# A change to a kernel

A Trainium2 kernel in raw Bass. Each change is traced through the code before it is run; then its result is given, and at the end why.

## The inputs

The reference program's inputs, by name, type and shape:

~~~text
x: float32 [16, 128, 256]
ctx_2048: float32 [16, 128, 256]
g_xattn: float32 [1]
g_ffn: float32 [1]
L0_xattn_gamma: float32 []
L0_ffn_gate_w: float32 [256, 768]
L0_ffn_up_w: float32 [256, 768]
L0_ffn_down_w: float32 [768, 256]
L0_ffn_gate_scale: float32 [768]
L0_ffn_up_scale: float32 [768]
L0_ffn_down_scale: float32 [256]
~~~

## The kernel

This version passes the check below.

~~~python
import concourse.bass as bass
from concourse import mybir
from contextlib import ExitStack
NB = 16
D = 128
L = 256
NH = 8
DH = D // NH
P = 128
LT = L // P
NPART = 3
GB = P // DH
NG = NB // GB
HH = NH // 2
NPROD = 6
RUNS = [(0, 3, 0), (3, 2, 1), (5, 1, 2)]
KS = DH * NPROD
SAVES = [(0, 0, 8), (1, 0, 4), (1, 4, 8), (2, 0, 8), (3, 0, 8)]
MAXROWS = 2
RING = 4
QUAD = 4
SLOTW = 32
I = 768
IT = I // P
HT = L // P
CH = 4
NCH = NB // CH
TOK = CH * P
EPS = 1e-5
E4M3_MIN_EXP = 2.0 ** -6
E4M3_MAGIC = 1.5 * 2.0 ** 20
def build(nc, x, ctx, g_xattn, g_ffn, gamma, gate_w, up_w, down_w, gate_scale, up_scale, down_scale, out):
    f32, f32r, bf16, f16, u32 = (mybir.dt.float32, mybir.dt.float32r, mybir.dt.bfloat16,
                                 mybir.dt.float16, mybir.dt.uint32)
    ALU = mybir.AluOpType
    ACT = mybir.ActivationFunctionType
    AX = mybir.AxisListType
    es = ExitStack()
    with es:
        def sb(name, shape, dt=f32):
            return es.enter_context(nc.sbuf_tensor(name, shape, dt))
        def sem(name):
            return es.enter_context(nc.semaphore(name))
        def sems(name, n=RING):
            return [sem(f"{name}{j}") for j in range(n)]
        parts_scr = nc.dram_tensor("parts_scr", (2, NB, DH, NPART, NH, L), bf16, kind="Internal").ap()
        u_scr = nc.dram_tensor("u_scr", (NB, QUAD, P // QUAD, 2, L), f32, kind="Internal").ap()
        r_scr = nc.dram_tensor("r_scr", (NB, 2, QUAD, L), f32, kind="Internal").ap()
        ident = sb("ident", [P, P])
        x_sb = sb("x_sb", [P, NG * NH, L])
        c_sb = sb("c_sb", [P, NG * NH, L])
        xn = sb("xn", [P, NH, L])
        rest = sb("rest", [P, HH, L])
        parts = sb("parts", [P, 2, NPART, NH, L], bf16)
        ctx_t = sb("ctx_t", [P, RING, L])
        st = sb("st", [P, RING, 2, NH, L], bf16)
        q_st, k_st = st[:, :, 0], st[:, :, 1]
        neg_max = sb("neg_max", [P, 2, QUAD * LT])
        max_t = sb("max_t", [QUAD * LT, 2, MAXROWS, P], bf16)
        p_t = sb("p_t", [P, 2, NH, LT * L])
        rest_v = p_t[:, 1, 0:2, :].rearrange("p a l -> p (a l)").rearrange("p (h l) -> p h l", h=HH)
        v_t = sb("v_t", [P, 2, LT, NH, SLOTW])
        u_sb = sb("u_sb", [P, 2, 2, L])
        s_sp = sb("s_sp", [P, GB * NH * L // P])
        r_sp = sb("r_sp", [P, GB * NH * L // P])
        u_n, r_n = c_sb[:, 0:NH, :], c_sb[:, NH:2 * NH, :]
        stats = sb("stats", [P, NB, 6])
        mv = sb("mv", [P, NB, 2])
        veps = sb("veps", [P, NB])
        rstd = sb("rstd", [P, NB])
        mhalf = sb("mhalf", [P, NB])
        gates = sb("gates", [P, 3])
        tanhs = sb("tanhs", [P, 2])
        c_att = sb("c_att", [P, 1])
        gs = sb("gs", [P, IT])
        us = sb("us", [P, IT])
        gs_half = sb("gs_half", [P, IT])
        gus = sb("gus", [P, IT])
        ds_row = sb("ds_row", [P, L])
        w_all = sb("w_all", [P, 3, HT * I])
        held = parts[:].rearrange("p m c h l -> p (m c h l)")
        x_t = held[:, 0:NCH * 2 * HT * TOK].bitcast(f16).rearrange("p (c a t n) -> p c a t n", c=NCH, a=2, t=HT)
        w_exp = held[:, held.shape[1] - 3 * 2 * HT * I:].bitcast(f32).rearrange("p (m n) -> p m n", m=3)
        w_gu = sb("w_gu", [P, 2, HT * I], f16)
        wg, wu = (w_gu[:, m].rearrange("p (t n) -> p t n", t=HT) for m in range(2))
        wd = sb("wd", [P, IT, L], f32r)
        def as_parts(ap):
            return ap.bitcast(bf16).rearrange("p (c h l) -> p c h l", c=NPART, h=HH)
        q_parts, k_parts = ([parts[:, m, :, 0:HH], parts[:, m, :, HH:NH]] for m in range(2))
        k_parts += [as_parts(w_all[:, n]) for n in range(2)]
        q_parts += [as_parts(w_all[:, 2]), as_parts(w_gu[:].rearrange("p m n -> p (m n)"))]
        xn2 = xn[:, 0:CH, :]
        th, ga, fu = (p_t[:, 0, 2 * m:2 * m + 2, :] for m in range(3))
        f_hi = sb("f_hi", [P, IT, TOK], f32r)
        f_lo = sb("f_lo", [P, IT, TOK], f32r)
        yo, o_sb = p_t[:, 1, 0:2, :], p_t[:, 1, 2:4, :]
        zeros = sb("zeros", [1, TOK], f16)
        ps = es.enter_context(nc.psum_tensor("ps", [P, 8, 512], f32))
        PS_S, PS_ST, PS_U, PS_M = 0, 4, 6, 7
        NSB, NTB = 4, 2
        PS_GU, PS_T, PS_Y = 0, 4, 6
        PS_T0 = 2
        WD = 2
        x_in = sems("x_in", 2 * NG)
        c_in = sems("c_in", 2 * NG)
        ctx_in = sems("ctx_in")
        gates_in = sem("gates_in")
        scales_in = sem("scales_in")
        w_in = sems("w_in", 3)
        consts = sem("consts")
        ones_set = sem("ones_set")
        veps_ok = sem("veps_ok")
        rstd_ok = sem("rstd_ok")
        tanh_ok = sem("tanh_ok")
        coef_ok = sem("coef_ok")
        xn_ok = sem("xn_ok")
        q_split = sem("q_split")
        q_hi = sem("q_hi")
        q_rest = sem("q_rest")
        q_last = sem("q_last")
        k_hi = sem("k_hi")
        k_rest = sem("k_rest")
        k_split = sem("k_split")
        scr_out = sems("scr_out", len(SAVES))
        q_in = sems("q_in")
        k_in = sems("k_in")
        k_first = sem("k_first")
        mx_in = [sems(f"mx_in{q}_") for q in range(2)]
        s_ok = sem("s_ok")
        max_ok = sem("max_ok")
        mt_ok = sem("mt_ok")
        mt_hi = sem("mt_hi")
        mt_split = sem("mt_split")
        st_ok = sem("st_ok")
        exp_ok = sem("exp_ok")
        vt_ok = sem("vt_ok")
        vt_sb = sem("vt_sb")
        pv_ok = sem("pv_ok")
        u_ok = sem("u_ok")
        u_out = sems("u_out")
        u_in = sems("u_in", NG)
        sum_in = sems("sum_in", NG)
        rec_ok = sem("rec_ok")
        rec_out = sems("rec_out", NG)
        rec_in = sems("rec_in", NG)
        att_ok = sem("att_ok")
        x1_ok = sem("x1_ok")
        dve = sem("dve_order")
        pool_o = sem("pool_order")
        taken = sems("taken", 2)
        w_exp_ok = sem("w_exp_ok")
        w_and = sem("w_and")
        w_sum = sem("w_sum")
        w_ok = sem("w_ok")
        v2_ok = sem("v2_ok")
        r2_ok = sem("r2_ok")
        n2_ok = sem("n2_ok")
        t_ok = sem("t_ok")
        hi_ok = sem("hi_ok")
        lo_ok = sem("lo_ok")
        gu_ok = sem("gu_ok")
        th_ok = sem("th_ok")
        fu_ok = sem("fu_ok")
        fh_ok = sem("fh_ok")
        fl_ok = sem("fl_ok")
        y_ok = sem("y_ok")
        o_ok = sem("o_ok")
        out_ok = sem("out_ok")
        n2_stats = sem("n2_stats")
        n2_aggr = sem("n2_aggr")
        ga_ok = sem("ga_ok")
        yo_ok = sem("yo_ok")
        block = es.enter_context(nc.Block())
        def load_half(eng, src, dst, done, n):
            g = n // 2
            for h in range(HH * (n % 2), HH * (n % 2 + 1)):
                eng.dma_start(dst[:, NH * g + h, :], src[GB * g:GB * (g + 1), DH * h:DH * (h + 1), :]
                              ).then_inc(done[n], 16)
        def load_stack(eng, b, s, m, done):
            for c, count, part in RUNS:
                first_part, nparts = (0, count) if m else (part, 1)
                src = parts_scr[m, bass.ds(b, 1), :, first_part:first_part + nparts].rearrange(
                    "a d c h l -> (a c) d (h l)")
                if nparts < count:
                    src = src.broadcast_to([count, DH, NH * L])
                eng.dma_start(st[DH * c:DH * (c + count), s, m].rearrange("p h l -> p (h l)"), src
                              ).then_inc(done, 16)
        STACK = 16 * len(RUNS)
        def slot_free(eng, i, k):
            if has(i, k, -1):
                eng.wait_ge(st_ok, NH * (RING * i + k))
        def saved(eng, i, k):
            if first(i):
                for n in {0: (2,), 3: (3, 4)}.get(k, ()):
                    eng.wait_ge(scr_out[n], 32)
        def has(i, k, off):
            return not isinstance(i, int) or 0 <= RING * i + k + off < NB
        def apart(eng, which):
            eng.sem_inc(taken[which], 1)
        def first(i):
            return isinstance(i, int) and i == 0
        def final(i):
            return isinstance(i, int) and i == NB // RING - 1
        def rs(i, k, off):
            return i + (k + off) // RING, (k + off) % RING
        def steps(eng, step):
            for k in range(RING):
                step(0, k)
            with eng.Fori(1, NB // RING - 1) as i:
                for k in range(RING):
                    step(i, k)
            for k in range(RING):
                step(NB // RING - 1, k)
            step(NB // RING, 0)
        @block.sync
        def _(sp):
            def load_ctx(b, slot):
                sp.dma_start(ctx_t[:, slot, :], ctx[bass.ds(b, 1)].rearrange("a p l -> (a p) l")
                             ).then_inc(ctx_in[slot], 16)
            def save(n):
                half, b0, b1 = SAVES[n]
                g, h = half // 2, HH * (half % 2)
                for m, src, done, count in ((0, q_parts[half], *((q_last, 1) if half == 3 else (q_split, half + 1))),
                                            (1, k_parts[half], k_split, half + 1)):
                    sp.wait_ge(done, count)
                    dst = parts_scr[m, GB * g + b0:GB * g + b1, :, :, h:h + HH, :].rearrange(
                        "b d c h l -> (b d) c (h l)")
                    sp.dma_start(dst, src[DH * b0:DH * b1].rearrange("p c h l -> p c (h l)")).then_inc(scr_out[n], 16)
            def load_maxima(i, k, off, quad):
                r, s = rs(i, k, off)
                sp.wait_ge(mt_split, 2 * (RING * r + s) + quad + 1)
                for part in range(MAXROWS):
                    dst = q_st[KS + part:KS + part + 1, s, QUAD * quad:QUAD * (quad + 1)]
                    sp.dma_start(dst.rearrange("p h l -> p (h l)"),
                                 max_t[:, quad, part, :]).then_inc(mx_in[quad][s], 16)
            load_half(sp, x, x_sb, x_in, 0)
            load_half(sp, ctx, c_sb, c_in, 1)
            load_half(sp, x, x_sb, x_in, 1)
            load_ctx(0, 0)
            for dst, src in ((gates[:, 0:1], g_xattn), (gates[:, 1:2], g_ffn), (gates[:, 2:3], gamma)):
                sp.dma_start(dst, src.rearrange("(a c) -> a c", c=1).broadcast_to([P, 1])).then_inc(gates_in, 16)
            load_half(sp, ctx, c_sb, c_in, 2)
            load_half(sp, x, x_sb, x_in, 2)
            save(0)
            load_half(sp, ctx, c_sb, c_in, 3)
            save(1)
            load_half(sp, x, x_sb, x_in, 3)
            for n in range(2):
                sp.wait_ge(scr_out[n], 32)
            load_stack(sp, 0, 0, 0, q_in[0])
            load_stack(sp, 0, 0, 1, k_first)
            save(2)
            for b in (1, 2):
                load_stack(sp, b, b, 0, q_in[b])
            load_ctx(1, 1)
            save(3)
            load_maxima(0, 0, 0, 0)
            load_maxima(0, 0, 0, 1)
            for b in range(2, RING):
                load_ctx(b, b)
            def load_sums(g):
                for b in range(GB * g, GB * (g + 1)):
                    sp.wait_ge(u_out[b % RING], 16 * (b // RING + 1))
                for half in range(2):
                    sp.dma_start(s_sp[64 * half:64 * (half + 1), :], u_scr[GB * g:GB * (g + 1), :, 0, half, :]
                                 ).then_inc(sum_in[g], 16)
            def load_heads(g, half):
                if half == 0:
                    if g:
                        sp.wait_ge(x1_ok, 2)
                    else:
                        sp.wait_ge(k_split, 2 * NG)
                for j in range(QUAD):
                    sp.dma_start(u_n[:, QUAD * half + j, :], u_scr[GB * g:GB * (g + 1), j, 1:1 + DH, half, :]
                                 ).then_inc(u_in[g], 16)
            def save_reciprocals(g):
                sp.wait_ge(rec_ok, g + 1)
                for half in range(2):
                    sp.dma_start(r_scr[GB * g:GB * (g + 1), half].rearrange("b j l -> b (j l)"),
                                 r_sp[64 * half:64 * (half + 1), :]).then_inc(rec_out[g], 16)
            def load_reciprocals(g):
                sp.wait_ge(rec_out[g], 32)
                src = r_scr[GB * g:GB * (g + 1)].rearrange("b f j l -> b (f j l)")
                src = src.rearrange("b (a n) -> b a n", a=1).broadcast_to([GB, DH, NH * L])
                sp.dma_start(r_n.rearrange("p h l -> p (h l)"), src).then_inc(rec_in[g], 16)
            def step(i, k):
                b = RING * i + k
                if has(i, k, 1):
                    load_maxima(i, k, 1, 0)
                if has(i, k, -1):
                    r, s = rs(i, k, -1)
                    sp.wait_ge(u_ok, b)
                    sp.dma_start(u_scr[bass.ds(b - 1, 1)].rearrange("a j r f l -> (a j r) (f l)"),
                                 u_sb[:, s % 2].rearrange("p f l -> p (f l)")).then_inc(u_out[s], 16)
                if has(i, k, 4):
                    sp.wait_ge(vt_ok, b + 1)
                    load_ctx(b + 4, k)
                if has(i, k, 3):
                    slot_free(sp, i, k)
                    load_stack(sp, b + 3, (k + 3) % RING, 0, q_in[(k + 3) % RING])
                if has(i, k, 1):
                    load_maxima(i, k, 1, 1)
                if first(i) and k == 0:
                    save(4)
                saved(sp, i, k)
                if final(i) and k == 0:
                    load_sums(0)
                    load_heads(0, 0)
                if final(i) and k == 1:
                    save_reciprocals(0)
                    load_heads(0, 1)
                    load_reciprocals(0)
            steps(sp, step)
            load_sums(1)
            load_heads(1, 0)
            save_reciprocals(1)
            load_heads(1, 1)
            load_reciprocals(1)
            def store(c, g, h):
                sp.wait_ge(o_ok, c + 1)
                for q in range(CH):
                    src = o_sb.rearrange("p a n -> p (a n)")[:, L * q:L * (q + 1)]
                    sp.dma_start(out[GB * g:GB * (g + 1), DH * (h + q):DH * (h + q + 1), :], src).then_inc(out_ok, 16)
            for c in range(NCH):
                store(c, c * CH // NH, c * CH % NH)
            sp.wait_ge(out_ok, 16 * NB)
        @block.gpsimd
        def _(pool):
            n_pool = [0]
            def link(ins):
                n_pool[0] += 1
                ins.then_inc(pool_o, 1)
                pool.wait_ge(pool_o, n_pool[0])
            load_half(pool, ctx, c_sb, c_in, 0)
            link(nc.gpsimd.memset(v_t[:].rearrange("p a t h c -> p (a t h c)"), 0.0))
            nc.gpsimd.memset(v_t[:].rearrange("p a t h c -> p (a t h) c")[:, :, 0:1], 1.0).then_inc(consts, 1)
            link(nc.gpsimd.memset(ident[:], 0.0))
            nc.gpsimd.affine_select(out=ident[:], in_=ident[:], compare_op=ALU.not_equal, fill=1.0, base=0,
                                    pattern=[[-1, P]], channel_multiplier=1).then_inc(consts, 1)
            nc.gpsimd.memset(mhalf[:], -0.5).then_inc(consts, 1)
            nc.gpsimd.memset(zeros[:], 0.0).then_inc(consts, 1)
            pool.wait_ge(consts, 4)
            def rstd_half(n):
                pool.wait_ge(veps_ok, n + 1)
                at = slice(HH * n, HH * (n + 1))
                nc.gpsimd.tensor_tensor(rstd[:, at], veps[:, at], mhalf[:, at], ALU.pow).then_inc(rstd_ok, 1)
            def heads(n):
                return slice(HH * (n % 2), HH * (n % 2 + 1))
            def flat(ap):
                return ap.rearrange("p h l -> p (h l)")
            def k_low(n):
                k, part = flat(c_sb[:, HH * n:HH * (n + 1), :]), k_parts[n]
                pool.wait_ge(k_hi, 2 * n + 1)
                pool.wait_ge(c_in[n], 16 * HH)
                if n:
                    pool.wait_ge(k_split, n)
                nc.gpsimd.tensor_tensor(flat(rest[:]), k, flat(part[:, 0]), ALU.subtract).then_inc(k_rest, 1)
                if n < 3:
                    rstd_half(n)
                pool.wait_ge(k_hi, 2 * n + 2)
                nc.gpsimd.tensor_tensor(flat(part[:, 2]), flat(rest[:]), flat(part[:, 1]),
                                        ALU.subtract).then_inc(k_split, 1)
            for n in range(2 * NG):
                k_low(n)
            for n in range(2):
                pool.wait_ge(scr_out[n], 32)
            for b in (1, 2):
                load_stack(pool, b, b, 1, k_in[b])
            rstd_half(3)
            pool.wait_ge(q_hi, 1)
            pool.wait_ge(k_split, 2 * NG)
            part = q_parts[3]
            nc.gpsimd.tensor_tensor(flat(rest[:]), flat(xn[:, heads(3), :]), flat(part[:, 0]),
                                    ALU.subtract).then_inc(q_rest, 1)
            pool.wait_ge(q_hi, 2)
            nc.gpsimd.tensor_tensor(flat(part[:, 2]), flat(rest[:]), flat(part[:, 1]),
                                    ALU.subtract).then_inc(q_last, 1)
            def rounded(m):
                raw, exp = (a[:, bass.ds(m, 1), :].rearrange("p a n -> p (a n)") for a in (w_all, w_exp))
                to = wd[:].rearrange("p t n -> p (t n)")
                if m is not WD:
                    to = w_gu[:, bass.ds(m, 1), :].rearrange("p a n -> p (a n)")
                pool.wait_ge(w_exp_ok, m + 1)
                nc.gpsimd.tensor_tensor(raw, raw, exp, ALU.add).then_inc(w_sum, 1)
                pool.wait_ge(w_sum, m + 1)
                nc.gpsimd.tensor_tensor(to, raw, exp, ALU.subtract).then_inc(w_ok, 1)
            def attention(g, n):
                pool.wait_ge(u_in[g], 128)
                pool.wait_ge(rec_in[g], 16)
                u = flat(u_n[:, heads(n), :])
                nc.gpsimd.tensor_tensor(u, u, flat(r_n[:, heads(n), :]), ALU.mult).then_inc(att_ok, 1)
            def rstd_chunk(c):
                pool.wait_ge(v2_ok, CH * (c + 1))
                nc.gpsimd.tensor_tensor(rstd[:, bass.ds(CH * c, CH)], veps[:, bass.ds(CH * c, CH)],
                                        mhalf[:, 0:CH], ALU.pow).then_inc(r2_ok, 1)
            def load_weight(m, w):
                src = w.rearrange("(t p) n -> p t n", p=P)
                pool.dma_start(w_all[:, m].rearrange("p (t n) -> p t n", t=src.shape[1]), src).then_inc(w_in[m], 16)
            def step(i, k):
                b = RING * i + k
                if has(i, k, 3):
                    slot_free(pool, i, k)
                    load_stack(pool, b + 3, (k + 3) % RING, 1, k_in[(k + 3) % RING])
                saved(pool, i, k)
                if first(i) and k == 3:
                    load_weight(0, gate_w)
                    load_weight(1, up_w)
                if final(i):
                    if k == 0:
                        load_weight(WD, down_w)
                        for dst, src in ((gs, gate_scale), (us, up_scale)):
                            pool.dma_start(dst[:], src.rearrange("(t p) -> p t", p=P),
                                           allow_slow_non_contiguous=True).then_inc(scales_in, 16)
                        pool.dma_start(ds_row[:], down_scale.rearrange("(a c) -> a c", a=1).broadcast_to([P, L])
                                       ).then_inc(scales_in, 16)
                if not isinstance(i, int) and k == 1:
                    rounded(i - 1)
                if final(i) and k == 1:
                    rounded(WD)
                if final(i) and k == 2:
                    attention(0, 0)
                    attention(0, 1)
                    rstd_chunk(0)
            steps(pool, step)
            def result(c):
                pool.wait_ge(yo_ok, c + 1)
                if not isinstance(c, int) or c > 0:
                    pool.wait_ge(out_ok, 16 * CH * c)
                x1 = x_sb[:, bass.ds(CH * c, CH), :].rearrange("p h l -> p (h l)")
                nc.gpsimd.tensor_tensor(o_sb.rearrange("p a n -> p (a n)"), yo.rearrange("p a n -> p (a n)"), x1,
                                        ALU.add).then_inc(o_ok, 1)
            def chunk(c, start, last):
                for it in range(IT):
                    n = IT * c + it
                    pool.wait_ge(fh_ok, n + 1)
                    nc.gpsimd.tensor_tensor(f_lo[:, it, :], fu[:, it % 2, :], f_hi[:, it, :].bitcast(f32),
                                            ALU.subtract).then_inc(fl_ok, 1)
                    if it == 0 and not last:
                        rstd_chunk(c + 1)
                    if it == 3 and not start:
                        result(c - 1)
                    if it >= 4 and start:
                        attention(1, it - 4)
            chunk(0, True, False)
            with pool.Fori(1, NCH - 1) as c:
                chunk(c, False, False)
            chunk(NCH - 1, False, True)
            result(NCH - 1)
        @block.scalar
        def _(act):
            for n in range(2 * NG):
                at, part = slice(HH * n, HH * (n + 1)), k_parts[n]
                act.wait_ge(c_in[n], 16 * HH)
                nc.scalar.copy(part[:, 0], c_sb[:, at, :]).then_inc(k_hi, 1)
                act.wait_ge(k_rest, n + 1)
                nc.scalar.copy(part[:, 1], rest[:]).then_inc(k_hi, 1)
            act.wait_ge(gates_in, 48)
            nc.scalar.activation(tanhs[:], gates[:, 0:2], ACT.Tanh).then_inc(tanh_ok, 1)
            def v_out(i, k, off):
                r, s = rs(i, k, off)
                b = RING * r + s
                act.wait_ge(vt_ok, b + 1)
                act.wait_ge(consts, 4)
                if has(i, k, off - 2):
                    act.wait_ge(pv_ok, b - 1)
                src = ps[:, PS_M, 0:LT * P].rearrange("p (t h d) -> p t h d", t=LT, h=NH)
                nc.scalar.copy(v_t[:, s % 2, :, :, 1:1 + DH], src).then_inc(vt_sb, 1)
            v_out(0, 0, 0)
            part = q_parts[3]
            act.wait_ge(xn_ok, NH * NG)
            nc.scalar.copy(part[:, 0], xn[:, HH:NH, :]).then_inc(q_hi, 1)
            act.wait_ge(q_rest, 1)
            nc.scalar.copy(part[:, 1], rest[:]).then_inc(q_hi, 1)
            def step(i, k):
                b = RING * i + k
                for h in range(NH):
                    if has(i, k, 0):
                        act.wait_ge(st_ok, NH * b + h + 1)
                        if h == 0 and has(i, k, -2):
                            act.wait_ge(pv_ok, b - 1)
                        nc.scalar.activation(p_t[:, k % 2, h, :], ps[:, PS_ST + h % NTB, :], ACT.Exp,
                                             scale=DH ** -0.5).then_inc(exp_ok, 1)
                    if h == 3 and has(i, k, -1):
                        r, s = rs(i, k, -1)
                        act.wait_ge(pv_ok, b)
                        if has(i, k, -3):
                            r3, s3 = rs(i, k, -3)
                            act.wait_ge(u_out[s3], 16 * (r3 + 1))
                        nc.scalar.copy(u_sb[:, s % 2].rearrange("p f l -> p (f l)"), ps[:, PS_U, :]).then_inc(u_ok, 1)
                    if h == 4 and has(i, k, 1):
                        v_out(i, k, 1)
            steps(act, step)
            def chunk_high(c, bank=PS_T):
                act.wait_ge(t_ok, c + 1)
                nc.scalar.copy(x_t[:, bass.ds(c, 1), 0].rearrange("p c t n -> p (c t) n"),
                               ps[:, bank:bank + HT, :]).then_inc(hi_ok, 1)
            def gate_tanh(n, it, start):
                act.wait_ge(gu_ok, n + 1)
                if not start:
                    act.wait_ge(ga_ok, n - 1)
                nc.scalar.activation(th[:, it % 2, :], ps[:, PS_GU + 2 * (it % 2), :], ACT.Tanh,
                                     scale=gs_half[:, it:it + 1]).then_inc(th_ok, 1)
            def fused_high(n, it):
                act.wait_ge(fu_ok, n + 1)
                nc.scalar.copy(f_hi[:, it, :], fu[:, it % 2, :]).then_inc(fh_ok, 1)
            def chunk(c, start, last):
                for it in range(IT):
                    n = IT * c + it
                    gate_tanh(n, it, start and it < 2)
                    if it > 0 or not start:
                        fused_high(n - 1, (it - 1) % IT)
                    if it == 4 and not last:
                        chunk_high(c + 1)
            chunk_high(0, PS_T0)
            act.wait_ge(coef_ok, 1)
            chunk(0, True, False)
            with act.Fori(1, NCH - 1) as c:
                chunk(c, False, False)
            chunk(NCH - 1, False, True)
            fused_high(IT * NCH - 1, IT - 1)
        @block.vector
        def _(v):
            n_dve = [0]
            def link(ins):
                n_dve[0] += 1
                ins.then_inc(dve, 1)
                v.wait_ge(dve, n_dve[0])
            def stats_half(n):
                tiles = range(HH * n, HH * (n + 1))
                v.wait_ge(x_in[n], 16 * HH)
                for t in tiles:
                    last = nc.vector.bn_stats(stats[:, t, :], x_sb[:, t, :])
                link(last)
                for t in tiles:
                    last = nc.vector.bn_aggr(mv[:, t, :], stats[:, t, :])
                link(last)
                at = slice(HH * n, HH * (n + 1))
                nc.vector.tensor_scalar(veps[:, at], mv[:, at, 1], EPS, None, ALU.add).then_inc(veps_ok, 1)
            def normalise_half(n):
                v.wait_ge(rstd_ok, n + 1)
                if n >= 2:
                    v.wait_ge(q_split, n - 1)
                for t in range(HH * n, HH * (n + 1)):
                    nc.vector.tensor_scalar(xn[:, t % NH, :], x_sb[:, t, :], mv[:, t, 0:1], rstd[:, t:t + 1],
                                            ALU.subtract, ALU.mult).then_inc(xn_ok, 1)
            def split_half(n):
                at = slice(HH * (n % 2), HH * (n % 2 + 1))
                part = q_parts[n]
                v.wait_ge(xn_ok, HH * (n + 1))
                if n:
                    v.wait_ge(q_split, n)
                link(nc.vector.tensor_copy(part[:, 0], xn[:, at, :]))
                link(nc.vector.tensor_tensor(rest_v, xn[:, at, :], part[:, 0], ALU.subtract))
                link(nc.vector.tensor_copy(part[:, 1], rest_v))
                nc.vector.tensor_tensor(part[:, 2], rest_v, part[:, 1], ALU.subtract).then_inc(q_split, 1)
            nc.vector.memset(st[KS:KS + 32, :, 1].rearrange("p s h l -> p s (h l)").bitcast(u32), 0x3F803F80
                             ).then_inc(ones_set, 1)
            stats_half(0)
            normalise_half(0)
            stats_half(1)
            split_half(0)
            normalise_half(1)
            split_half(1)
            stats_half(2)
            normalise_half(2)
            split_half(2)
            v.wait_ge(tanh_ok, 1)
            link(nc.vector.tensor_tensor(c_att[:], tanhs[:, 0:1], gates[:, 2:3], ALU.mult))
            def coefficients():
                v.wait_ge(scales_in, 48)
                nc.vector.tensor_scalar(ds_row[:], ds_row[:], tanhs[:, 1:2], None, ALU.mult)
                nc.vector.tensor_scalar(gs_half[:], gs[:], 0.5, None, ALU.mult).then_inc(coef_ok, 1)
                v.wait_ge(coef_ok, 1)
                link(nc.vector.tensor_tensor(gus[:], gs_half[:], us[:], ALU.mult))
            def reduce_max(n, before, h, quad):
                v.wait_ge(s_ok, n + 1)
                if h == 0 and before is not None:
                    v.wait_ge(mt_ok, before)
                nc.vector.tensor_reduce(neg_max[:, quad, LT * h:LT * (h + 1)],
                                        ps[:, PS_S + h, :].rearrange("p (t l) -> p t l", t=LT),
                                        axis=AX.X, op=ALU.max, negate=True).then_inc(max_ok, 1)
            def split_max(i, k, off, quad):
                r, s = rs(i, k, off)
                b = RING * r + s
                v.wait_ge(mt_ok, 2 * b + quad + 1)
                if has(i, k, off - 1):
                    r1, s1 = rs(i, k, off - 1)
                    v.wait_ge(mx_in[quad][s1], 32 * (r1 + 1))
                src = ps[0:QUAD * LT, PS_M, 0:P]
                nc.vector.tensor_copy(max_t[:, quad, 0, :], src).then_inc(mt_hi, 1)
                v.wait_ge(mt_hi, 2 * b + quad + 1)
                nc.vector.tensor_tensor(max_t[:, quad, 1, :], src, max_t[:, quad, 0, :],
                                        ALU.subtract).then_inc(mt_split, 1)
            for idx in range(8):
                reduce_max(idx, None, idx % 4, idx // 4)
                if idx == 5:
                    split_max(0, 0, 0, 0)
            stats_half(3)
            normalise_half(3)
            for idx in range(8, 12):
                reduce_max(idx, 1, idx % 4, 0)
                if idx == 9:
                    split_max(0, 0, 0, 1)
            def step(i, k):
                b = RING * i + k
                for n in range(8):
                    if has(i, k, 1 if n < 4 else 2):
                        reduce_max(8 * b + 12 + n, 2 * b + 2 + n // 4, n % 4, 1 if n < 4 else 0)
                    if n == 1 and has(i, k, 1):
                        split_max(i, k, 1, 0)
                    if n == 6 and has(i, k, 1):
                        split_max(i, k, 1, 1)
            def binades(m):
                raw, exp = (a[:, bass.ds(m, 1), :].rearrange("p a n -> p (a n)") for a in (w_all, w_exp))
                for n in (WD,) if m is WD else range(WD):
                    v.wait_ge(w_in[n], 16)
                nc.vector.tensor_scalar(exp.bitcast(u32), raw.bitcast(u32), 0x7F800000, None,
                                        ALU.bitwise_and).then_inc(w_and, 1)
                v.wait_ge(w_and, m + 1)
                nc.vector.tensor_scalar(exp, exp, E4M3_MIN_EXP, E4M3_MAGIC, ALU.max, ALU.mult).then_inc(w_exp_ok, 1)
            def reciprocals(g):
                v.wait_ge(sum_in[g], 32)
                if g:
                    v.wait_ge(rec_out[g - 1], 32)
                nc.vector.reciprocal(r_sp[:], s_sp[:]).then_inc(rec_ok, 1)
            def add_attention(g, n):
                v.wait_ge(att_ok, 2 * g + n + 1)
                at = slice(HH * n, HH * (n + 1))
                xh = x_sb[:, NH * g + HH * n:NH * g + HH * (n + 1), :].rearrange("p h l -> p (h l)")
                nc.vector.scalar_tensor_tensor(xh, u_n[:, at, :].rearrange("p h l -> p (h l)"), c_att[:, 0:1], xh,
                                               ALU.mult, ALU.add).then_inc(x1_ok, 1)
            def norm_chunk(c):
                v.wait_ge(x1_ok, c + 1)
                for q in range(CH):
                    t = CH * c + q
                    nc.vector.bn_stats(stats[:, q, :], x_sb[:, bass.ds(t, 1), :].rearrange("p a l -> p (a l)")
                                       ).then_inc(n2_stats, 1)
                for q in range(CH):
                    v.wait_ge(n2_stats, CH * c + q + 1)
                    apart(v, 1)
                    nc.vector.bn_aggr(mv[:, q, :], stats[:, q, :]).then_inc(n2_aggr, 1)
                v.wait_ge(n2_aggr, CH * c + CH)
                nc.vector.tensor_scalar(veps[:, bass.ds(CH * c, CH)], mv[:, 0:CH, 1], EPS, None,
                                        ALU.add).then_inc(v2_ok, CH)
            def norm_apply(c):
                v.wait_ge(r2_ok, c + 1)
                if not isinstance(c, int) or c > 0:
                    v.wait_ge(t_ok, c)
                for q in range(CH):
                    t = CH * c + q
                    nc.vector.tensor_scalar(xn2[:, q, :], x_sb[:, bass.ds(t, 1), :].rearrange("p a l -> p (a l)"),
                                            mv[:, q, 0:1], rstd[:, bass.ds(t, 1)],
                                            ALU.subtract, ALU.mult).then_inc(n2_ok, 1)
            def chunk_low(c, bank=PS_T):
                v.wait_ge(hi_ok, c + 1)
                hi, lo = (x_t[:, bass.ds(c, 1), part].rearrange("p c t n -> p (c t) n") for part in range(2))
                nc.vector.tensor_tensor(lo, ps[:, bank:bank + HT, :], hi, ALU.subtract).then_inc(lo_ok, 1)
            def step_v(i, k):
                if not isinstance(i, int) and k == 1:
                    binades(i - 1)
                if final(i):
                    if k == 1:
                        binades(WD)
                        coefficients()
                    if k == 2:
                        reciprocals(0)
                    if k == 3:
                        add_attention(0, 0)
                        norm_chunk(0)
                        norm_apply(0)
                        add_attention(0, 1)
                step(i, k)
            steps(v, step_v)
            chunk_low(0, PS_T0)
            def scale_out(c):
                v.wait_ge(y_ok, c + 1)
                if not isinstance(c, int) or c > 0:
                    v.wait_ge(o_ok, c)
                nc.vector.tensor_tensor(yo.rearrange("p a (b l) -> p a b l", b=2),
                                        ps[:, PS_Y:PS_Y + 2, :].rearrange("p a (b l) -> p a b l", b=2),
                                        ds_row[:].rearrange("p (a b l) -> p a b l", a=1, b=1).broadcast_to([P, 2, 2, L]),
                                        ALU.mult).then_inc(yo_ok, 1)
            def chunk(c, start, last):
                for it in range(IT):
                    n = IT * c + it
                    v.wait_ge(th_ok, n + 1)
                    nc.vector.scalar_tensor_tensor(ga[:, it % 2, :], th[:, it % 2, :], 1.0,
                                                   ps[:, PS_GU + 2 * (it % 2), :], ALU.add, ALU.mult).then_inc(ga_ok, 1)
                    v.wait_ge(ga_ok, n + 1)
                    if it >= 2 or not start:
                        v.wait_ge(fl_ok, n - 1)
                    nc.vector.scalar_tensor_tensor(fu[:, it % 2, :], ps[:, PS_GU + 2 * (it % 2) + 1, :],
                                                   gus[:, it:it + 1], ga[:, it % 2, :],
                                                   ALU.mult, ALU.mult).then_inc(fu_ok, 1)
                    if it == 0 and not last:
                        norm_chunk(c + 1)
                    if start and it == 1:
                        reciprocals(1)
                    if it == 2 and not start:
                        scale_out(c - 1)
                    if it == 3 and not last:
                        norm_apply(c + 1)
                    if it == 4 and not last:
                        chunk_low(c + 1)
                    if start and it == 5:
                        add_attention(1, 0)
                        add_attention(1, 1)
            chunk(0, True, False)
            with v.Fori(1, NCH - 1) as c:
                chunk(c, False, False)
            chunk(NCH - 1, False, True)
            scale_out(NCH - 1)
        @block.tensor
        def _(pe):
            def scores(idx, r, s, h):
                if not isinstance(idx, int) or idx >= NSB:
                    pe.wait_ge(max_ok, idx - NSB + 1)
                for t in range(LT):
                    last = nc.tensor.matmul(ps[:, PS_S + h % NSB, L * t:L * (t + 1)],
                                            q_st[0:KS, s, h, P * t:P * (t + 1)], k_st[0:KS, s, h, :],
                                            start=True, stop=True)
                last.then_inc(s_ok, 1)
            def scores_t(i, k, h):
                b = RING * i + k
                if h % QUAD == 0:
                    pe.wait_ge(mx_in[h // QUAD][k], 32 * (i + 1))
                if h >= NTB or has(i, k, -1):
                    pe.wait_ge(exp_ok, NH * b + h - NTB + 1)
                for t in range(LT):
                    last = nc.tensor.matmul(ps[:, PS_ST + h % NTB, L * t:L * (t + 1)],
                                            k_st[0:KS + MAXROWS, k, h, P * t:P * (t + 1)],
                                            q_st[0:KS + MAXROWS, k, h, :], start=True, stop=True)
                last.then_inc(st_ok, 1)
            def transpose_max(i, k, off, quad):
                r, s = rs(i, k, off)
                b = RING * r + s
                pe.wait_ge(max_ok, 8 * b + 4 * (quad + 1))
                if quad == 0:
                    if has(i, k, off - 1):
                        pe.wait_ge(mt_split, 2 * b)
                    pe.wait_ge(vt_sb, b if has(i, k, off - 1) else 1)
                else:
                    pe.wait_ge(mt_split, 2 * b + 1)
                    pe.wait_ge(vt_sb, b + 1)
                nc.tensor.transpose(ps[0:QUAD * LT, PS_M, 0:P], neg_max[:, quad, :], ident[:]).then_inc(mt_ok, 1)
            def transpose_ctx(i, k, off):
                r, s = rs(i, k, off)
                b = RING * r + s
                pe.wait_ge(ctx_in[s], 16 * (r + 1))
                if has(i, k, off - 1):
                    pe.wait_ge(mt_split, 2 * b + 1)
                for t in range(LT):
                    last = nc.tensor.transpose(ps[:, PS_M, P * t:P * (t + 1)], ctx_t[:, s, P * t:P * (t + 1)], ident[:])
                last.then_inc(vt_ok, 1)
            def weighted(i, k, off, quad, t):
                r, s = rs(i, k, off)
                b = RING * r + s
                if t == 0:
                    pe.wait_ge(exp_ok, NH * b + QUAD * (quad + 1))
                    if quad == 0:
                        pe.wait_ge(vt_sb, b + 1)
                        if has(i, k, off - 1):
                            pe.wait_ge(u_ok, b)
                for j in range(QUAD):
                    h = QUAD * quad + j
                    last = nc.tensor.matmul(ps[32 * j:32 * (j + 1), PS_U, L * quad:L * (quad + 1)],
                                            v_t[:, s % 2, t, h, :], p_t[:, s % 2, h, L * t:L * (t + 1)],
                                            start=(t == 0), stop=(t == LT - 1))
                if quad == 1 and t == LT - 1:
                    last.then_inc(pv_ok, 1)
            def transposes(c, bank=PS_T):
                pe.wait_ge(n2_ok, CH * (c + 1))
                for q in range(CH):
                    for ht in range(HT):
                        last = nc.tensor.transpose(ps[:, bank + ht, P * q:P * (q + 1)],
                                                   xn2[:, q, P * ht:P * (ht + 1)], ident[:])
                last.then_inc(t_ok, 1)
            pe.wait_ge(consts, 4)
            transpose_ctx(0, 0, 0)
            pe.wait_ge(q_in[0], STACK)
            pe.wait_ge(k_first, STACK)
            for idx in range(8):
                scores(idx, 0, 0, idx)
                if idx == 5:
                    transpose_max(0, 0, 0, 0)
            pe.wait_ge(q_in[1], STACK)
            pe.wait_ge(k_in[1], STACK)
            for idx in range(8, 12):
                scores(idx, 0, 1, idx - 8)
                if idx == 9:
                    transpose_max(0, 0, 0, 1)
            pe.wait_ge(ones_set, 1)
            def step(i, k):
                b = RING * i + k
                for h in range(NH):
                    if has(i, k, 0):
                        scores_t(i, k, h)
                    if final(i) and k == RING - 1 and h == HH:
                        pe.wait_ge(max_ok, NH * NB)
                        transposes(0, PS_T0)
                    off = 1 if h < QUAD else 2
                    if has(i, k, off):
                        r, s = rs(i, k, off)
                        if h == QUAD:
                            pe.wait_ge(q_in[s], STACK * (r + 1))
                            pe.wait_ge(k_in[s], STACK * (r if s == 0 else r + 1))
                        scores(8 * b + 12 + h, r, s, (h + QUAD) % NH)
                    if h == 0 and has(i, k, 1):
                        transpose_max(i, k, 1, 0)
                    if h in (1, 2) and has(i, k, -1):
                        weighted(i, k, -1, 1, h - 1)
                    if h == 3 and has(i, k, 1):
                        transpose_ctx(i, k, 1)
                    if h in (5, 6) and has(i, k, 0):
                        weighted(i, k, 0, 0, h - 5)
                    if h == 7 and has(i, k, 1):
                        transpose_max(i, k, 1, 1)
            steps(pe, step)
            def gate_up(c, it, start):
                n = IT * c + it
                if it == 0:
                    pe.wait_ge(lo_ok, c + 1)
                if it >= 2 or not start:
                    pe.wait_ge(fu_ok, n - 1)
                for m, w in enumerate((wg, wu)):
                    for j in range(2 * HT):
                        ht, part = j // 2, j % 2
                        last = nc.tensor.matmul(ps[:, PS_GU + 2 * (it % 2) + m, :], w[:, ht, P * it:P * (it + 1)],
                                                x_t[:, bass.ds(c, 1), part, ht, :].rearrange("p c n -> p (c n)"),
                                                start=(j == 0), stop=(j == 2 * HT - 1))
                last.then_inc(gu_ok, 1)
            def down(c, it):
                pe.wait_ge(fl_ok, IT * c + it + 1)
                if it == 0 and (not isinstance(c, int) or c > 0):
                    pe.wait_ge(yo_ok, c)
                if it == 0:
                    for n in range(CH // 2):
                        nc.tensor.matmul(ps[:, PS_Y + n, :], zeros[:, 0:P], zeros[:], start=True, stop=False)
                for q in range(CH):
                    for part, f in enumerate((f_hi, f_lo)):
                        last = nc.tensor.matmul(ps[:, PS_Y + q // 2, L * (q % 2):L * (q % 2 + 1)],
                                                f[:, it, P * q:P * (q + 1)], wd[:, it, :],
                                                start=False, stop=(it == IT - 1 and part == 1 and q % 2 == 1))
                if it == IT - 1:
                    last.then_inc(y_ok, 1)
            pe.wait_ge(u_ok, NB)
            pe.wait_ge(mt_split, 2 * NB)
            pe.wait_ge(exp_ok, NH * NB)
            pe.wait_ge(w_ok, 3)
            def chunk(c, start, last):
                for it in range(IT):
                    gate_up(c, it, start)
                    if it >= 3:
                        down(c, it - 3)
                    elif not start:
                        down(c - 1, it + 3)
                    if it == 4 and not last:
                        transposes(c + 1)
            chunk(0, True, False)
            with pe.Fori(1, NCH - 1) as c:
                chunk(c, False, False)
            chunk(NCH - 1, False, True)
            for it in range(3, IT):
                down(NCH - 1, it)
_INS = ["x", "ctx_2048", "g_xattn", "g_ffn", "L0_xattn_gamma", "L0_ffn_gate_w", "L0_ffn_up_w", "L0_ffn_down_w",
        "L0_ffn_gate_scale", "L0_ffn_up_scale", "L0_ffn_down_scale"]
def kernel(**inputs):
    import numpy as np
    import concourse.bacc as bacc
    from concourse import mybir
    from concourse.bass_utils import run_bass_kernel_spmd
    nc = bacc.Bacc("TRN2", target_bir_lowering=False, num_devices=1)
    arrays, args = {}, []
    for name in _INS:
        a = np.ascontiguousarray(inputs[name])
        if a.ndim == 0:
            a = a.reshape(1)
        arrays[f"in_{name}"] = a
        args.append(nc.dram_tensor(f"in_{name}", a.shape, mybir.dt.from_np(a.dtype), kind="ExternalInput").ap())
    shape = (NB, D, L)
    result = nc.dram_tensor("out_x", shape, mybir.dt.float32, kind="ExternalOutput").ap()
    build(nc, *args, result)
    r = run_bass_kernel_spmd(nc, [arrays], core_ids=[0])
    return r.results[0]["out_x"]
~~~

## The check

Each version is built for the chip and then run in the instruction-level simulator with its race detector on. The run must end, and the outputs must be finite and agree with the reference within bounds. A version can fail by a data race, a semaphore race, a deadlock, NaN or inf, wrong values, a read of memory that it has not written, or a refusal by the build. The simulator fills memory that was never written with NaN and refuses most reads of bytes that still belong to an earlier tile. The race detector takes semaphore waits and drains, with what follows from them, as order. Queue order serves between TensorE's matmuls and transposes, except in the row-tile case below; on another engine it does not order a compute instruction's write after an earlier compute instruction's read, whatever the distance. It also counts as data races, when nothing orders them, two engines on one PSUM bank and 32-partition quadrant, reads included; two matmuls from different row tiles of one tiling mode into one bank and quadrant; and two Pool instructions in which different Q7 cores both read or both write the same 16 partitions, the cores being counted from each operand's start partition. A wait on an engine's compute instruction covers its earlier compute instructions. Most reads of SBUF or PSUM bytes last written under another tensor's name are refused, padding included.

## Change 1, to the kernel above

~~~diff
--- before.py
+++ after.py
@@ -138,11 +138,11 @@
         pv_ok = sem("pv_ok")
         u_ok = sem("u_ok")
         u_out = sems("u_out")
-        u_in = sems("u_in", NG)
+        u_in = sems("u_in", 2 * NG)
         sum_in = sems("sum_in", NG)
         rec_ok = sem("rec_ok")
         rec_out = sems("rec_out", NG)
-        rec_in = sems("rec_in", NG)
+        rec_in = sems("rec_in", 2 * NG)
         att_ok = sem("att_ok")
         x1_ok = sem("x1_ok")
         dve = sem("dve_order")
@@ -272,17 +272,19 @@
                         sp.wait_ge(k_split, 2 * NG)
                 for j in range(QUAD):
                     sp.dma_start(u_n[:, QUAD * half + j, :], u_scr[GB * g:GB * (g + 1), j, 1:1 + DH, half, :]
-                                 ).then_inc(u_in[g], 16)
+                                 ).then_inc(u_in[2 * g + half], 16)
             def save_reciprocals(g):
                 sp.wait_ge(rec_ok, g + 1)
                 for half in range(2):
                     sp.dma_start(r_scr[GB * g:GB * (g + 1), half].rearrange("b j l -> b (j l)"),
                                  r_sp[64 * half:64 * (half + 1), :]).then_inc(rec_out[g], 16)
-            def load_reciprocals(g):
-                sp.wait_ge(rec_out[g], 32)
-                src = r_scr[GB * g:GB * (g + 1)].rearrange("b f j l -> b (f j l)")
-                src = src.rearrange("b (a n) -> b a n", a=1).broadcast_to([GB, DH, NH * L])
-                sp.dma_start(r_n.rearrange("p h l -> p (h l)"), src).then_inc(rec_in[g], 16)
+            def load_reciprocals(g, half):
+                if half == 0:
+                    sp.wait_ge(rec_out[g], 32)
+                src = r_scr[GB * g:GB * (g + 1), half].rearrange("b j l -> b (j l)")
+                src = src.rearrange("b (a n) -> b a n", a=1).broadcast_to([GB, DH, HH * L])
+                sp.dma_start(r_n[:, HH * half:HH * (half + 1), :].rearrange("p h l -> p (h l)"), src
+                             ).then_inc(rec_in[2 * g + half], 16)
             def step(i, k):
                 b = RING * i + k
                 if has(i, k, 1):
@@ -308,14 +310,17 @@
                     load_heads(0, 0)
                 if final(i) and k == 1:
                     save_reciprocals(0)
+                    load_reciprocals(0, 0)
+                if final(i) and k == 2:
                     load_heads(0, 1)
-                    load_reciprocals(0)
+                    load_reciprocals(0, 1)
             steps(sp, step)
             load_sums(1)
             load_heads(1, 0)
             save_reciprocals(1)
+            load_reciprocals(1, 0)
             load_heads(1, 1)
-            load_reciprocals(1)
+            load_reciprocals(1, 1)
             def store(c, g, h):
                 sp.wait_ge(o_ok, c + 1)
                 for q in range(CH):
@@ -385,8 +390,8 @@
                 pool.wait_ge(w_sum, m + 1)
                 nc.gpsimd.tensor_tensor(to, raw, exp, ALU.subtract).then_inc(w_ok, 1)
             def attention(g, n):
-                pool.wait_ge(u_in[g], 128)
-                pool.wait_ge(rec_in[g], 16)
+                pool.wait_ge(u_in[2 * g + n], 16 * HH)
+                pool.wait_ge(rec_in[2 * g + n], 16)
                 u = flat(u_n[:, heads(n), :])
                 nc.gpsimd.tensor_tensor(u, u, flat(r_n[:, heads(n), :]), ALU.mult).then_inc(att_ok, 1)
             def rstd_chunk(c):
@@ -419,8 +424,8 @@
                     rounded(WD)
                 if final(i) and k == 2:
                     attention(0, 0)
+                    rstd_chunk(0)
                     attention(0, 1)
-                    rstd_chunk(0)
             steps(pool, step)
             def result(c):
                 pool.wait_ge(yo_ok, c + 1)
@@ -439,8 +444,8 @@
                         rstd_chunk(c + 1)
                     if it == 3 and not start:
                         result(c - 1)
-                    if it >= 4 and start:
-                        attention(1, it - 4)
+                    if it in (3, 4) and start:
+                        attention(1, it - 3)
             chunk(0, True, False)
             with pool.Fori(1, NCH - 1) as c:
                 chunk(c, False, False)
@@ -465,6 +470,10 @@
                     act.wait_ge(pv_ok, b - 1)
                 src = ps[:, PS_M, 0:LT * P].rearrange("p (t h d) -> p t h d", t=LT, h=NH)
                 nc.scalar.copy(v_t[:, s % 2, :, :, 1:1 + DH], src).then_inc(vt_sb, 1)
+            def chunk_high(c, bank=PS_T):
+                act.wait_ge(t_ok, c + 1)
+                nc.scalar.copy(x_t[:, bass.ds(c, 1), 0].rearrange("p c t n -> p (c t) n"),
+                               ps[:, bank:bank + HT, :]).then_inc(hi_ok, 1)
             v_out(0, 0, 0)
             part = q_parts[3]
             act.wait_ge(xn_ok, NH * NG)
@@ -489,11 +498,9 @@
                         nc.scalar.copy(u_sb[:, s % 2].rearrange("p f l -> p (f l)"), ps[:, PS_U, :]).then_inc(u_ok, 1)
                     if h == 4 and has(i, k, 1):
                         v_out(i, k, 1)
+                    if final(i) and k == RING - 1 and h == 6:
+                        chunk_high(0, PS_T0)
             steps(act, step)
-            def chunk_high(c, bank=PS_T):
-                act.wait_ge(t_ok, c + 1)
-                nc.scalar.copy(x_t[:, bass.ds(c, 1), 0].rearrange("p c t n -> p (c t) n"),
-                               ps[:, bank:bank + HT, :]).then_inc(hi_ok, 1)
             def gate_tanh(n, it, start):
                 act.wait_ge(gu_ok, n + 1)
                 if not start:
@@ -511,7 +518,6 @@
                         fused_high(n - 1, (it - 1) % IT)
                     if it == 4 and not last:
                         chunk_high(c + 1)
-            chunk_high(0, PS_T0)
             act.wait_ge(coef_ok, 1)
             chunk(0, True, False)
             with act.Fori(1, NCH - 1) as c:
@@ -660,16 +666,16 @@
                     binades(i - 1)
                 if final(i):
                     if k == 1:
+                        reciprocals(0)
                         binades(WD)
                         coefficients()
-                    if k == 2:
-                        reciprocals(0)
                     if k == 3:
                         add_attention(0, 0)
                         norm_chunk(0)
                         norm_apply(0)
-                        add_attention(0, 1)
                 step(i, k)
+                if final(i) and k == 3:
+                    add_attention(0, 1)
             steps(v, step_v)
             chunk_low(0, PS_T0)
             def scale_out(c):
@@ -702,9 +708,8 @@
                         norm_apply(c + 1)
                     if it == 4 and not last:
                         chunk_low(c + 1)
-                    if start and it == 5:
-                        add_attention(1, 0)
-                        add_attention(1, 1)
+                    if start and it >= 4:
+                        add_attention(1, it - 4)
             chunk(0, True, False)
             with v.Fori(1, NCH - 1) as c:
                 chunk(c, False, False)
~~~

### Trace

1. The hunks in order.
 - `u_in` and `rec_in` grow from 2 to 4 semaphores.
 - `load_heads` increments `u_in[2*g+half]`.
 - `load_reciprocals(g, half)` loads four of the eight heads of `r_n` and increments `rec_in[2*g+half]`.
 - SP's last quarter: the first reciprocal half goes at k=1; `load_heads(0,1)` and the second half at k=2. The tail for group 1 is split likewise.
 - Pool: `attention` waits on half-sized counts, `rstd_chunk(0)` moves before `attention(0,1)`, and `attention(1,n)` moves from it=4,5 to it=3,4.
 - ACT: `chunk_high` is defined earlier, and its chunk 0 call (PSUM banks 2,3 into `x_t`) moves to the last block, h=6.
 - DVE: `reciprocals(0)` moves from k=2 to k=1, `add_attention(0,1)` moves after `step`, and `add_attention(1,n)` goes to it=4,5.

2. Counts. `load_heads` issues QUAD=4 DMAs of 16 into one semaphore, 64 in all; `attention` waits `16 * HH` = 64. `rec_in[2g+half]` receives one DMA, 16, and 16 is awaited. No other wait names either list. Each wait asks for the full sum, so no early engine completion of one DMA can stand in for another; the Trainium skill's page on DMA states that only the full count means landed. Four more semaphores stay below the 256 on the core, of which some are reserved.

3. Shapes of the new reciprocal load. `r_scr` is (16,2,4,256). `r_scr[8g:8g+8, half]` becomes [8,1024], then [8,1,1024], then broadcast to [8,16,1024] with HH*L=1024. The destination `r_n[:, 4*half:4*half+4, :]` is [128,1024]. Partition 16b+d takes batch b. Head 4*half+j takes row j of that half, the same place as the old `(f j l)` layout. The values agree.

4. Is the second half issued without the DRAM write ordered? `if half == 0: sp.wait_ge(rec_out[g], 32)` stands earlier on the same SP queue, and 32 covers both saved halves. So half 1 follows the wait too.

5. Are older reads of `c_sb` finished before `r_n[:,0:4]` (c_sb 8..11) is overwritten? `load_heads(0,0)` at final k=0 waits `k_split` 4, the last Pool subtraction, and Pool had waited `k_hi` for ACT's reads. All later SP loads sit behind that wait. `load_heads(0,1)` at k=2 reads `u_scr` batches 0..7, whose `u_out` waits are in `load_sums(0)` at k=0. For group 1, `load_heads(1,0)` waits `x1_ok` 2, which implies both DVE reads of `u_n` and, through `att_ok` 2, both Pool reads of `r_n`. The remaining group 1 loads follow on SP. Closed.

6. Does DVE's earlier `reciprocals(0)` at k=1 block a cycle? It waits `sum_in[0]` 32. SP issues `load_sums(0)` at k=0 after `load_maxima(...,1)` for block 13, which waits `mt_split` 28; DVE gives 28 at n=6 of its k=0 step. The `u_ok` 12 wait in the same SP step is met by ACT's h=3 copy after PE's `weighted` at h=1,2 of b=12, whose score waits (`max_ok` 105..107) are below the 108 already made by b=11. So sums arrive. SP's next k=1 `load_maxima` waits `mt_split` 29, made later by DVE in k=1, after `binades(WD)` and `coefficients`, whose loads Pool issued at k=0. No cycle.

7. `r_sp` and `s_sp` reuse: `load_sums(1)` overwrites `s_sp` after SP's `rec_ok` 1 wait; `reciprocals(1)` waits `rec_out[0]` 32 before it overwrites `r_sp`. Both waits remain.

8. Pool at final k=2: `attention(0,0)` needs `u_in[0]` 64 and `rec_in[0]` 16, both issued by SP at k=0 and k=1. It then waits `v2_ok` 4 in `rstd_chunk(0)`. DVE produces that at k=3: `add_attention(0,0)` needs `att_ok` 1, then `norm_chunk(0)` needs `x1_ok` 1. Neither needs `attention(0,1)`. `norm_apply(0)` gets `r2_ok` 1, then DVE waits `att_ok` 2, which Pool makes next from SP's k=2 loads. DVE's `step` at k=3 has b+1=16, so every `has` is false; moving `add_attention(0,1)` after it does not alter the DVE order. `attention(0,1)` touches heads 4..7 only, and `rstd_chunk` touches `rstd`, so the neighbours share no bytes.

9. The moved ACT copy. At b=15, PE runs `transposes(0, PS_T0)` at h=4 before `scores_t` for h=5 needs anything from this copy; wait: PE order there is scores_t(4), transposes, then scores_t(5),(6). Correction of wording: transposes follow `scores_t(4)` and precede `scores_t(5)`. ACT's h=6 activation already waited `st_ok` 127, which PE makes after the transposes, so `t_ok` 1 is met and ACT cannot stall there. PE's `scores_t(7)` needs `exp_ok` 126, the h=5 activation, issued before the copy.

10. Does the copy collide in PSUM? It reads banks 2,3. PE at that time writes banks 4,5 (`scores_t`) and 6 (`weighted`); the last DVE maxima reads are covered by `max_ok` 128 before the transposes. `gate_up(0,0)` writes banks 0,1 behind `lo_ok` 1, hence behind `hi_ok` 1, and it=1 writes 2,3 later still. DVE's `chunk_low(0)` waits `hi_ok`. No shared bank.

11. Does its write collide in SBUF? Chunk 0 part 0 of `x_t` is elements 0..1023 of `held`. `w_exp` starts at 12288-9216=3072, so the weight rounding does not touch it. Those bytes held `q_parts[0]`, read by `save(0)`; SP waited `scr_out[0]` 32 before loading `q_in[0]`, which PE waited for, and `t_ok` 1 follows from that. The closing line is `act.wait_ge(t_ok, c + 1)`.

12. Chunk 0 of the FFN. Pool at it=3 does `f_lo` (needs `fh_ok` 4), then `attention(1,0)`, needing `rec_ok` 2, which DVE makes at it=1. DVE at it=4 waits `fl_ok` 3, does `chunk_low(1)`, then `att_ok` 3. `fh_ok` 4 comes from ACT's it=4 before its `chunk_high(1)`, so Pool reaches it. `chunk_low(1)` needs `hi_ok` 2, from PE's transposes(1), from `n2_ok` 8 made by DVE at it=3; `rstd_chunk(1)` is at Pool's it=0. At it=5 DVE needs `att_ok` 4: Pool's it=4 needs `fh_ok` 5, from ACT's it=5 after `gu_ok` 6, where PE needs only `fu_ok` 4. No cycle. `att_ok` still reads 3 then 4 in order, and `norm_chunk(2)` awaits `x1_ok` 3 in chunk 1.

13. Weighing. Counts, layouts, buffer reuse and the engine chains all close. The riskiest new access is ACT's early write of `x_t` from banks 2,3 amid attention, closed by its `t_ok` wait and PE's `max_ok` wait before the transposes. The forecast is a pass.

Verdict before the run: it passes the check (chance of passing: 91 in 100).

### Result

The version passed the check.

## Why change 1 passed

A near version failed with a semaphore race:

~~~text
SemaphoreRace: SP (I-428) increments semaphore 168:u_in0 from 64 to 80 and is not ordered after Pool (I-668)'s wait for it >= 64, which can be met by SP (I-403) (incremented it to 16), SP (I-404) (incremented it to 32), SP (I-405) (incremented it to 48), SP (I-406) (incremented it to 64) and also by SP (I-404) (incremented it to 32), SP (I-405) (incremented it to 48), SP (I-406) (incremented it to 64) and this update: on hardware the wait may pass after either.
~~~

From that version to this one:

~~~diff
--- before.py
+++ after.py
@@ -139,9 +139,9 @@
         u_ok = sem("u_ok")
         u_out = sems("u_out")
-        u_in = sems("u_in", NG)
+        u_in = sems("u_in", 2 * NG)
         sum_in = sems("sum_in", NG)
         rec_ok = sem("rec_ok")
         rec_out = sems("rec_out", NG)
-        rec_in = sems("rec_in", NG)
+        rec_in = sems("rec_in", 2 * NG)
         att_ok = sem("att_ok")
         x1_ok = sem("x1_ok")
@@ -273,5 +273,5 @@
                 for j in range(QUAD):
                     sp.dma_start(u_n[:, QUAD * half + j, :], u_scr[GB * g:GB * (g + 1), j, 1:1 + DH, half, :]
-                                 ).then_inc(u_in[g], 16)
+                                 ).then_inc(u_in[2 * g + half], 16)
             def save_reciprocals(g):
                 sp.wait_ge(rec_ok, g + 1)
@@ -285,5 +285,5 @@
                 src = src.rearrange("b (a n) -> b a n", a=1).broadcast_to([GB, DH, HH * L])
                 sp.dma_start(r_n[:, HH * half:HH * (half + 1), :].rearrange("p h l -> p (h l)"), src
-                             ).then_inc(rec_in[g], 16)
+                             ).then_inc(rec_in[2 * g + half], 16)
             def step(i, k):
                 b = RING * i + k
@@ -391,6 +391,6 @@
                 nc.gpsimd.tensor_tensor(to, raw, exp, ALU.subtract).then_inc(w_ok, 1)
             def attention(g, n):
-                pool.wait_ge(u_in[g], 16 * HH * (n + 1))
-                pool.wait_ge(rec_in[g], 16 * (n + 1))
+                pool.wait_ge(u_in[2 * g + n], 16 * HH)
+                pool.wait_ge(rec_in[2 * g + n], 16)
                 u = flat(u_n[:, heads(n), :])
                 nc.gpsimd.tensor_tensor(u, u, flat(r_n[:, heads(n), :]), ALU.mult).then_inc(att_ok, 1)
~~~

The easiest place to break is the split of group 0's head loads into two batches, each awaited separately. `load_heads(0, 0)` issues four DMAs of 16, and `load_heads(0, 1)` four more from a later SP step.

In the near version both batches increment `u_in[g]`, while `attention(0, 0)` waits for `16 * HH * (n + 1)`, which is 64. The message shows that 64 can be reached by I-403 to I-406, or by I-404, I-405, I-406 and I-428. Those are likely the first batch and the first DMA of the second, so the wait could pass with one first-batch load still in flight. The message points to the rule: an increment ordered neither after the wait nor after the increments that the wait counted must not be able to meet it. The Trainium skill's DMA page gives the same hazard for DMAs in flight that share a semaphore.

Here `.then_inc(u_in[2 * g + half], 16)` and `pool.wait_ge(u_in[2 * g + n], 16 * HH)` give each half its own semaphore. Its whole total is 4 x 16 = 64, so only all four loads can meet the wait. `rec_in[2 * g + half]` does the same with one DMA and 16; its shared form likely had the same fault, though the message does not name it. The original kernel was safe because `pool.wait_ge(u_in[g], 128)` asked for all eight loads.

On a chip. No chip run of this version is shown, and a pass in the simulator leaves that open.

The trace in hindsight. The forecast was right. Step 2 decided it: 64 awaited out of 64 issued per semaphore, so no DMA of the other half can stand in. Step 13 gave first place to ACT's early `x_t` copy, but the near run shows that the shared load semaphore was the place that breaks.

Step 12 is too narrow at "PE needs only fu_ok 4". That is `gate_up`'s own wait; PE's queue has also passed `n2_ok` 8 in `transposes(1)` and `fl_ok` 2 in `down(0, 1)`, and ACT's `fh_ok` 5 needs `fu_ok` 5. DVE and Pool make all of these before DVE waits for `att_ok` 4, so the conclusion stands.

The pass settles, in the simulator, the doubts about deadlock and about banks 2 and 3.

To carry over. When a batch of DMAs on one semaphore is split so that a consumer waits for part of it, check whether increments of the later part can meet the earlier wait; a semaphore per part, awaited at its full total, rules that out.
